# A change to a kernel

A Trainium2 kernel in raw Bass. Each change is traced through the code before it is run; then its result is given, and at the end why.

## The inputs

From the reference program:

~~~python
kernel_name = 'mk_xattn_ffn_d4_seqx_r8_a664a6'
~~~

The reference program's inputs, by name, type and shape:

~~~text
x: float32 [8, 128, 128]
ctx_1024: float32 [8, 128, 128]
mask_Bx1xSxS2_bk0: bool [8, 1, 128, 128]
L0_xattn_Wq: float32 [128, 128]
L0_xattn_Wk: float32 [128, 128]
L0_xattn_Wv: float32 [128, 128]
L0_xattn_Wo: float32 [128, 128]
L0_ffn_Ws: float32 [128, 8]
L0_ffn_bs: float32 [8]
L0_ffn_W1: float32 [8, 128, 512]
L0_ffn_b1: float32 [8, 512]
L0_ffn_W2: float32 [8, 512, 128]
L0_ffn_b2: float32 [8, 128]
L1_xattn_W_q: float32 [128, 128]
L1_xattn_W_k: float32 [128, 128]
L1_xattn_W_v: float32 [128, 128]
L1_xattn_W_proj: float32 [128, 128]
L1_xattn_b_proj: float32 [128]
L1_ffn_w_gate: float32 [384, 128]
L1_ffn_w_up: float32 [384, 128]
L1_ffn_w_down: float32 [128, 384]
L2_xattn_Wq: float32 [128, 128]
L2_xattn_bq: float32 [128]
L2_xattn_Wkv: float32 [128, 256]
L2_xattn_bkv: float32 [256]
L2_xattn_Wo: float32 [128, 128]
L2_xattn_bo: float32 [128]
L2_ffn_centroids: float32 [8, 128]
L2_ffn_ln_g: float32 [8, 128]
L2_ffn_ln_b: float32 [8, 128]
L2_ffn_W1: float32 [8, 128, 512]
L2_ffn_b1: float32 [8, 512]
L2_ffn_W2: float32 [8, 512, 128]
L2_ffn_b2: float32 [8, 128]
L3_xattn_Wq: float32 [16, 128, 8]
L3_xattn_bq: float32 [16, 8]
L3_xattn_Wk: float32 [16, 128, 8]
L3_xattn_bk: float32 [16, 8]
L3_xattn_Wv: float32 [16, 128, 8]
L3_xattn_bv: float32 [16, 8]
L3_xattn_Wo: float32 [128, 128]
L3_xattn_bo: float32 [128]
L3_ffn_routers: float32 [4, 128, 16]
L3_ffn_W1: float32 [16, 128, 512]
L3_ffn_W2: float32 [16, 512, 128]
~~~

## The kernel

This version passes the check below. Parts that the changes do not touch are left out, as marked.

~~~python
import concourse.bass as bass
from concourse import mybir
from contextlib import ExitStack
F32 = mybir.dt.float32
BF16 = mybir.dt.bfloat16
I32 = mybir.dt.int32
U32 = mybir.dt.uint32
U8 = mybir.dt.uint8
ALU = mybir.AluOpType
ACT = mybir.ActivationFunctionType
AX = mybir.AxisListType
P = 128
B = 8
D = 128
H, DH = 16, 8
ROWS = 16
HC = 8
F = 512
FC = F // P
QF = 384
QC = QF // P
E8, E16 = 8, 16
NB8 = B + E8 - 1
NB16 = B + E16 - 1
CAP = 128
NT = 4
FILL = -(2.0 ** 100)
SCALE = float(DH) ** -0.5
EPS = 1e-5
MAGIC = 1.5 * 2.0 ** 23
QMAX = 32767.0
WMAX = 7.0
TINY = 1e-12
class Link:
    def __init__(self, sem):
        self.sem, self.n, self.turn = sem, 0, 0
    def __call__(self, eng, ins):
        ins.then_inc(self.sem, 1)
        self.n += 1
        eng.wait_ge(self.sem, self.turn + self.n)
    def enter(self, i, start, per):
        self.at, self.per, self.turn = self.n, per, (i - start) * per
    def leave(self, turns):
        assert self.n - self.at == self.per, (self.n - self.at, self.per)
        self.n, self.turn = self.at + self.per * turns, 0
class Mix:
    def __init__(self, layer, kind, E, nb, before, par, xt, logits, exps, route):
        self.layer, self.kind, self.E, self.nb = layer, kind, E, nb
        self.before, self.par = before, par
        self.xt, self.logits, self.exps, self.route = xt, logits, exps, route
    def stored(self, j, p):
        return 16 * self.par[p] + 8 * (j - p)
    def all_stored(self, p):
        return 16 * (self.par[p] + (self.nb + 1 - p) // 2)
M0 = Mix(0, "gelu", E8, B, 0, (0, 0), 1, 0, 0, None)
M1 = Mix(2, "relu", E8, NB8, B, (0, 0), 5, 1, 1, 0)
MC = [Mix(3, "silu", E16, NB16, B + NB8 + NB16 * i, ((NB8 + 1) // 2 + (NB16 + 1) // 2 * i, NB8 // 2 + NB16 // 2 * i),
          7 + i, 2 + i, 1 + i, 1 + i) for i in range(NT)]
def build(nc, a, out):
    ctx = ExitStack()
    with ctx:
        def sb(name, shape, dt=F32):
            return ctx.enter_context(nc.sbuf_tensor(name, shape, dt))
        sems = {}
        def S(name):
            if name not in sems:
                sems[name] = ctx.enter_context(nc.semaphore(name))
            return sems[name]
        def due(n):
            return not (isinstance(n, int) and n <= 0)
        x = sb("x", [P, B, D])
        xn = sb("xn", [P, B, D])
        xnT = sb("xnT", [P, B * P])
        ctxT = sb("ctxT", [P, B * P])
        KT = sb("KT", [P, 2, B, P])
        Va = sb("Va", [P, B, H, DH + 1])
        Qs = sb("Qs", [P, 2, P])
        Ks = sb("Ks", [P, 2, P])
        Qa = sb("Qa", [P, 2, P])
        Mp = sb("Mp", [P, H, ROWS])
        rs = sb("rs", [P, H])
        sel = sb("sel", [P, 4, DH + 1])
        o_sb = sb("o_sb", [P, D])
        oT = sb("oT", [P, P])
        scr = sb("scr", [P, 3 * QC * B * P])
        PT = scr[:, 0:2 * HC * P].rearrange("p (c n) -> p c n", c=2)
        QT = scr[:, 2048:4096].rearrange("p (c b q) -> p c b q", c=2, b=B)
        Km = scr[:, 4096:6144].rearrange("p (c j k) -> p c j k", c=2, j=HC)
        Qm = scr[:, 6144:8192].rearrange("p (c j q) -> p c j q", c=2, j=HC)
        ind = scr[:, 8192:9216].bitcast(BF16).rearrange("p (c n) -> p c n", c=2)
        wraw = scr[:, 7168:8448].rearrange("p (n d) -> p n d", n=10)
        work = scr[0:E8, 4096:5120]
# ... lines 93 to 108 left out
        onesb = sb("onesb", [P, P], BF16)
        hmask = sb("hmask", [P, HC])
        half = sb("half", [P, B])
        stats = sb("stats", [P, B, 6])
# ... lines 113 to 145 left out
        oU = hb
        Vs = hs[:, 0:H * (DH + 1)]
        hT = sb("hT", [P, F])
        yb = sb("yb", [P, D])
# ... lines 150 to 156 left out
        xs_d = nc.dram_tensor("xs_d", (NB16 * P, D), F32, kind="Internal").ap()
        ys_d = nc.dram_tensor("ys_d", (NB16 * P, D), F32, kind="Internal").ap()
        xn_d = nc.dram_tensor("xn_d", (B * P, D), F32, kind="Internal").ap()
        acc_d = nc.dram_tensor("acc_d", (B * P, D), F32, kind="Internal").ap()
# ... lines 161 to 167 left out
        QG, QU, QV = (scr[:, QC * B * P * n:QC * B * P * (n + 1)] for n in range(3))
        psum = ctx.enter_context(nc.psum_tensor("psum", [P, 8, 512], F32))
        bank = [psum[:, n, :] for n in range(8)]
        Qmf = [Qm[:, c, :, :].rearrange("p j q -> p (j q)") for c in range(2)]
        Kmf = [Km[:, c, :, :].rearrange("p j q -> p (j q)") for c in range(2)]
        Mpf = Mp[:, :, :].rearrange("p h r -> p (h r)")
        avs = bank[6][:, 0:H * (DH + 1)].rearrange("p (h n) -> p h n", h=H)
        VB = {2: 0, 3: 1}
        OB = {1: 0, 2: 1, 3: 2}
        PAD = [("wq", 0, 0), ("wk", 0, 1), ("wq", 2, 2), ("wk", 2, 3), ("wq", 3, 4), ("wk", 3, 5)]
        def pool_rstd(pool, link, n):
            pool.wait_ge(S("var_ready"), n + 1)
            link(pool, pool.tensor_scalar(rstd[:, :], mv[:, :, 1], EPS, None, ALU.add))
            pool.tensor_tensor(rstd[:, :], rstd[:, :], half[:, :], ALU.pow).then_inc(S("rstd_ready"), 1)
        def pool_attention(pool, L):
            n0 = B * L
            def keys(i):
                if due(n0 + i):
                    pool.wait_ge(S("weights_ps1"), n0 + i)
                pool.tensor_copy(Ks[:, :, :], KT[:, :, bass.ds(i, 1), :].rearrange("p c a k -> p c (a k)")
                                 ).then_inc(S("ks_ready"), 1)
            def values(i):
                if due(n0 + i):
                    pool.wait_ge(S("av1"), n0 + i)
                pool.tensor_copy(Vs, Va[:, bass.ds(i, 1), :, :].rearrange("p a h n -> p (a h n)")
                                 ).then_inc(S("vs_ready"), 1)
            def scores_operands(i):
                if due(n0 + i):
                    pool.wait_ge(S("scores1"), n0 + i)
                pool.tensor_copy(Qs[:, :, :], QT[:, :, bass.ds(i, 1), :].rearrange("p c a k -> p c (a k)"))
                pool.tensor_tensor(Km[:, :, :, :], KT[:, :, bass.ds(i, 1), :].to_broadcast([P, 2, HC, P]),
                                   hmask[:, :].unsqueeze(1).unsqueeze(3).to_broadcast([P, 2, HC, P]), ALU.mult
                                   ).then_inc(S("qk_ready"), 1)
            pool.wait_ge(S("k_copied"), 4 * L + 4)
# ... lines 202 to 213 left out
        def act_xnT(act, m):
            for n in range(2):
                act.wait_ge(S("xnT_ps"), 2 * m + n + 1)
                act.activation(xnT[:, 512 * n:512 * n + 512], bank[n], ACT.Copy).then_inc(S("xnT_copied"), 1)
        def act_attention(act, L):
            n0 = B * L
            def copies(dst, src_sem, done, row):
                for n in range(4):
                    h, c = n // 2, n % 2
                    act.wait_ge(S(src_sem), 4 * L + n + 1)
                    act.activation(dst[:, c, 4 * h:4 * h + 4, :].rearrange("p b k -> p (b k)"), bank[4 + n],
                                   ACT.Identity, bias=bcol[:, row, c:c + 1]).then_inc(S(done), 1)
            def exp(i, c):
                act.wait_ge(S(f"weights_ps{c}"), n0 + i + 1)
                if due(n0 + i):
                    act.wait_ge(S(f"av{c}"), n0 + i)
                act.activation(PT[:, c, :], psum[:, 4:6, :].rearrange("p a n -> p (a n)"), ACT.Exp, scale=SCALE
                               ).then_inc(S(f"exp{c}"), 1)
            def copy_oT(i):
                act.wait_ge(S("oT_ps"), n0 + i + 1)
                if due(n0 + i):
                    act.wait_ge(S("proj_ps"), n0 + i)
                act.activation(oT[:, :], bank[6][:, 256:384], ACT.Copy).then_inc(S("oT_copied"), 1)
            def copy_oU(i):
                act.wait_ge(S("av1"), n0 + i + 1)
                if due(n0 + i):
                    act.wait_ge(S("avs_ps"), n0 + i)
                act.activation(oU[:, :], bank[7], ACT.Copy).then_inc(S("oU_copied"), 1)
            copies(KT, "k_ps", "k_copied", 4 + L)
            act_xnT(act, XT[L])
            copies(QT, "q_ps", "q_copied", L)
            exp(0, 0)
            exp(0, 1)
            with act.Fori(1, B) as i:
                copy_oU(i - 1)
                exp(i, 0)
                exp(i, 1)
                copy_oT(i - 1)
            copy_oU(B - 1)
            copy_oT(B - 1)
        def dve_layernorm(dve, link, n, src, dst):
            for b in range(B):
                last = dve.bn_stats(stats[:, b, :], src[:, b, :])
            link(dve, last)
            for b in range(B):
                last = dve.bn_aggr(mv[:, b, :], stats[:, b, :])
            last.then_inc(S("var_ready"), 1)
            dve.wait_ge(S("rstd_ready"), n + 1)
            for b in range(B):
                dve.tensor_scalar(dst[:, b, :], src[:, b, :], mv[:, b, 0:1], rstd[:, b:b + 1],
                                  ALU.subtract, ALU.mult).then_inc(S("xn_ready"), 1)
        def dve_attention(dve, link, L):
            n0 = B * L
            def values():
                dve.wait_ge(S("ld_bo"), 16 * 5)
                for n in range(2):
                    dve.wait_ge(S("v_ps"), 2 * L + n + 1)
                    src = bank[2 + n].rearrange("p (b h d) -> p b h d", b=4, h=H)
                    dst = Va[:, 4 * n:4 * n + 4, :, 0:DH]
                    if L in VB:
                        for b in range(4):
                            last = dve.tensor_tensor(dst[:, b], src[:, b],
                                                     bv[:, VB[L], :].rearrange("p (h d) -> p h d", h=H), ALU.add)
                    else:
                        last = dve.tensor_copy(dst, src)
                last.then_inc(S("v_copied"), 1)
                dve.wait_ge(S("q_copied"), 4 * L + 4)
                dve.memset(bank[7], 0.0).then_inc(S("bank7_clear"), 1)
            def masked_queries(i):
                dve.wait_ge(S("max_ps"), n0 + i + 1)
                link(dve, dve.tensor_tensor(Qa[:, :, :], bank[4][:, 0:256].rearrange("p (c q) -> p c q", c=2),
                                            QT[:, :, bass.ds(i, 1), :].rearrange("p c a q -> p c (a q)"), ALU.add))
                if due(n0 + i):
                    dve.wait_ge(S("weights_ps1"), n0 + i)
                for c in range(2):
                    dve.tensor_tensor(Qm[:, c, :, :], Qa[:, c, :].unsqueeze(1).to_broadcast([P, HC, P]),
                                      hmask[:, :].unsqueeze(2).to_broadcast([P, HC, P]), ALU.mult
                                      ).then_inc(S("qm_ready"), 1)
            def normalise(i):
                dve.wait_ge(S("avs_ps"), n0 + i + 1)
                link(dve, dve.reciprocal(rs[:, :].unsqueeze(2), avs[:, :, DH:DH + 1]))
                if due(n0 + i):
                    dve.wait_ge(S("oT_ps"), n0 + i)
                dve.tensor_tensor(o_sb[:, :].rearrange("p (h d) -> p h d", h=H), avs[:, :, 0:DH],
                                  rs[:, :].unsqueeze(2).to_broadcast([P, H, DH]), ALU.mult
                                  ).then_inc(S("o_ready"), 1)
            def maxima(i, c):
                raw = psum[:, 2 * c:2 * c + 2, :]
                dve.wait_ge(S(f"scores{c}"), n0 + i + 1)
                if L == 0:
                    dve.tensor_scalar(ind[:, c, :], raw.rearrange("p a n -> p (a n)"), 0.0, FILL,
                                      ALU.is_equal, ALU.mult).then_inc(S(f"zeros{c}"), 1)
                    dve.wait_ge(S(f"masked{c}"), i + 1)
                if due(n0 + i):
                    dve.wait_ge(S("max_ps"), n0 + i)
                dve.tensor_reduce(Mp[:, HC * c:HC * c + HC, DH:DH + 1],
                                  raw.rearrange("p a (j k) -> p (a j) k", j=4), AX.X, ALU.max, negate=True
                                  ).then_inc(S(f"max{c}"), 1)
            def residual(i):
                dve.wait_ge(S("proj_ps"), n0 + i + 1)
                xi = x[:, bass.ds(i, 1), :].rearrange("p a d -> p (a d)")
                ins = dve.tensor_tensor(xi, xi, bank[6][:, 384:512], ALU.add)
                if L in OB:
                    link(dve, ins)
                    ins = dve.tensor_tensor(xi, xi, bo[:, OB[L], :], ALU.add)
                ins.then_inc(S("x_res"), 1)
            values()
            maxima(0, 0)
            maxima(0, 1)
            def body(i, first=False, last=False):
                masked_queries(i)
                if not first:
                    normalise(i - 1)
                if not last:
                    maxima(i + 1, 0)
                    maxima(i + 1, 1)
                if not first:
                    residual(i - 1)
            body(0, first=True)
            with dve.Fori(1, B - 1) as i:
                link.enter(i, 1, 2 + (L in OB))
                body(i)
                link.leave(B - 2)
            body(B - 1, last=True)
            normalise(B - 1)
            residual(B - 1)
            dve.wait_ge(S("x_res"), n0 + B)
        def pe_xnT(pe, m, ready, n, each=1):
            for b in range(B):
                pe.wait_ge(S(ready), n + each * b + 1)
                ins = pe.transpose(bank[b // 4][:, P * (b % 4):P * (b % 4) + P], xn[:, b, :], ident[:, :])
                if b % 4 == 3:
                    ins.then_inc(S("xnT_ps"), 1)
        def pe_attention(pe, L):
            n0 = B * L
            if L == 1:
                pe.wait_ge(S("y_ready"), M0.nb)
            if L == 2:
                pe.wait_ge(S("x_quantised"), 2)
                pe.wait_ge(S("b1_folded"), E8)
            if L == 3:
                pe.wait_ge(S("y_ready"), M0.nb + M1.nb)
            def project(w, src, n):
                h, c = n // 2, n % 2
                return pe.matmul(bank[4 + n], w[:, L, HC * c:HC * c + HC, :].rearrange("p h r -> p (h r)"),
                                 src[:, 512 * h:512 * h + 512], start=True, stop=True)
            def scores(i, c):
                pe.wait_ge(S("qk_ready"), n0 + i + 1)
                if due(n0 + i):
                    pe.wait_ge(S(f"max{c}"), n0 + i)
                for r in range(2):
                    ins = pe.matmul(bank[2 * c + r], Qs[:, c, :], Kmf[c][:, 512 * r:512 * r + 512], start=True, stop=L > 1,
                                    skip_group_check=L < 2)
                if L == 1:
                    for r in range(2):
                        ins = pe.matmul(bank[2 * c + r].rearrange("p (j k) -> p j k", j=4), identb[:, :],
                                        fill[:, bass.ds(i, 1), :].to_broadcast([P, 4, P]),
                                        start=False, stop=True, skip_group_check=True)
                ins.then_inc(S(f"scores{c}"), 1)
            def mask_zeros(i, c):
                pe.wait_ge(S(f"zeros{c}"), i + 1)
                for r in range(2):
                    ins = pe.matmul(bank[2 * c + r], identb[:, :], ind[:, c, 512 * r:512 * r + 512],
                                    start=False, stop=True, skip_group_check=True)
                ins.then_inc(S(f"masked{c}"), 1)
            def maxima(i):
                pe.wait_ge(S("max0"), n0 + i + 1)
                pe.wait_ge(S("max1"), n0 + i + 1)
                if due(n0 + i):
                    pe.wait_ge(S("exp1"), n0 + i)
                for c in range(2):
                    ins = pe.transpose(bank[4][:, P * c:P * c + P], Mpf[:, P * c:P * c + P], ident[:, :])
                ins.then_inc(S("max_ps"), 1)
            def weights(i, c):
                pe.wait_ge(S("qm_ready"), 2 * (n0 + i) + c + 1)
                if c == 0:
                    pe.wait_ge(S("ks_ready"), n0 + i + 1)
                    if due(n0 + i):
                        pe.wait_ge(S("exp1"), n0 + i)
                else:
                    pe.wait_ge(S("exp0"), n0 + i + 1)
                for r in range(2):
                    ins = pe.matmul(bank[4 + r], Ks[:, c, :], Qmf[c][:, 512 * r:512 * r + 512], start=True, stop=L > 1,
                                    skip_group_check=L < 2)
                for r in range(2):
                    if L == 0:
                        for j in range(4):
                            k = P * (4 * r + j)
                            ins = pe.matmul(bank[4 + r][:, P * j:P * j + P], ind[:, c, k:k + P], identb[:, :],
                                            start=False, stop=True, skip_group_check=True)
                    if L == 1:
                        ins = pe.matmul(bank[4 + r].rearrange("p (j k) -> p j k", j=4),
                                        fill[:, bass.ds(i, 1), :].rearrange("p a k -> p (a k)"),
                                        identb[:, :].unsqueeze(1).to_broadcast([P, 4, P]),
                                        start=False, stop=True, skip_group_check=True)
                ins.then_inc(S(f"weights_ps{c}"), 1)
            def attend(i, c):
                pe.wait_ge(S(f"exp{c}"), n0 + i + 1)
                if c == 0:
                    pe.wait_ge(S("vs_ready"), n0 + i + 1)
                    if due(n0 + i):
                        pe.wait_ge(S("oU_copied"), n0 + i)
                for h in range(HC):
                    g, j = (HC * c + h) // 4, h % 4
                    v = (DH + 1) * (HC * c + h)
                    ins = pe.matmul(bank[7][32 * j:32 * j + DH + 1, P * g:P * g + P], Vs[:, v:v + DH + 1],
                                    PT[:, c, P * h:P * h + P], start=True, stop=True)
                ins.then_inc(S(f"av{c}"), 1)
            def turn_outputs(i):
                pe.wait_ge(S("oU_copied"), n0 + i + 1)
                if due(n0 + i):
                    pe.wait_ge(S("x_res"), n0 + i)
                for g in range(4):
                    w = 4 * (DH + 1)
                    ins = pe.matmul(bank[6][:, w * g:w * g + w], oU[:, P * g:P * g + P],
                                    sel[:, :, :].rearrange("p j n -> p (j n)"), start=True, stop=True)
                ins.then_inc(S("avs_ps"), 1)
            def out_transpose(i):
                pe.wait_ge(S("o_ready"), n0 + i + 1)
                pe.transpose(bank[6][:, 256:384], o_sb[:, :], ident[:, :]).then_inc(S("oT_ps"), 1)
            def out_project(i):
                pe.wait_ge(S("oT_copied"), n0 + i + 1)
                pe.matmul(bank[6][:, 384:512], oT[:, :], wo[:, L, :], start=True, stop=True
                          ).then_inc(S("proj_ps"), 1)
            for n in range(4):
                project(wk, ctxT, n).then_inc(S("k_ps"), 1)
            for b in range(B):
                ins = pe.matmul(bank[2 + b // 4][:, P * (b % 4):P * (b % 4) + P], ctxT[:, P * b:P * b + P],
                                wv[:, L, :], start=True, stop=True)
                if b % 4 == 3:
                    ins.then_inc(S("v_ps"), 1)
            pe_xnT(pe, XT[L], "xn_ready", XR[L])
            for n in range(4):
                pe.wait_ge(S("xnT_copied"), 2 * XT[L] + n // 2 + 1)
                pe.wait_ge(S("k_copied"), 4 * L + n + 1)
                project(wq, xnT, n).then_inc(S("q_ps"), 1)
            pe.wait_ge(S("bank7_clear"), L + 1)
            def body(i, first=False, last=False):
                maxima(i)
                if not first:
                    attend(i - 1, 1)
                weights(i, 0)
                if not first:
                    turn_outputs(i - 1)
                if not last:
                    scores(i + 1, 0)
                    scores(i + 1, 1)
                weights(i, 1)
                if not first:
                    out_transpose(i - 1)
                if L == 0 and not last:
                    mask_zeros(i + 1, 0)
                    mask_zeros(i + 1, 1)
                attend(i, 0)
                if not first:
                    out_project(i - 1)
            for c in range(2):
                scores(0, c)
            if L == 0:
                for c in range(2):
                    mask_zeros(0, c)
            body(0, first=True)
            with pe.Fori(1, B - 1) as i:
                body(i)
            body(B - 1, last=True)
            attend(B - 1, 1)
            turn_outputs(B - 1)
            out_transpose(B - 1)
            out_project(B - 1)
        def steps(eng, nb, first, last, step, link=None, per=0):
            pairs = (nb - 3) // 2
            for j in range(first, 2):
                step(j, j % 2, lambda d, j=j: 0 <= j + d < nb)
            with eng.Fori(0, pairs) as t:
                if link:
                    link.enter(t, 0, 2 * per)
                for p in range(2):
                    step(2 + 2 * t + p, p, lambda d: True)
                if link:
                    link.leave(pairs)
            for j in range(2 + 2 * pairs, last):
                step(j, j % 2, lambda d, j=j: 0 <= j + d < nb)
        def expert(eng, m, j):
            if m.kind == "gelu":
                return j
            return eng.value_load(be[0:1, bass.ds(j, 1)], min_val=0, max_val=m.E - 1)
        def pe_blocks(pe, m):
            n0 = m.before
            w1, w2 = W1[m.layer], W2[m.layer]
            def tokens(j, p):
                pe.wait_ge(S(f"gathered{p}" if m.kind == "gelu" else f"xs_ld{p}"), m.stored(j, p) + 16)
                if due(n0 + j):
                    pe.wait_ge(S("xsT_copied"), n0 + j)
                pe.transpose(bank[0][:, 0:P], xs[:, p, :], ident[:, :]).then_inc(S("xsT_ps"), 1)
            def hidden(j, p):
                e = expert(pe, m, j)
                pe.wait_ge(S("xsT_copied"), n0 + j + 1)
                pe.matmul(bank[1], xsT[:, p, :], w1[:, bass.ds(e * F, F)], start=True, stop=True
                          ).then_inc(S("h_ps"), 1)
            def transposes(j):
                pe.wait_ge(S("h_ready"), n0 + j + 1)
                if due(n0 + j):
                    pe.wait_ge(S("hT_copied"), n0 + j)
                for c in range(FC):
                    ins = pe.transpose(bank[2][:, P * c:P * c + P], hs[:, P * c:P * c + P], ident[:, :])
                ins.then_inc(S("hT_ps"), 1)
            def outputs(j):
                e = expert(pe, m, j)
                pe.wait_ge(S("hT_copied"), n0 + j + 1)
                if due(n0 + j):
                    pe.wait_ge(S("y_ready"), n0 + j)
                for c in range(FC):
                    ins = pe.matmul(bank[3][:, 0:D], hT[:, P * c:P * c + P], w2[:, bass.ds(e * F + P * c, D)],
                                    start=c == 0, stop=c == FC - 1)
                ins.then_inc(S("y_ps"), 1)
            def step(j, p, ok):
                if ok(-1):
                    transposes(j - 1)
                if ok(1):
                    tokens(j + 1, 1 - p)
                if ok(0):
                    hidden(j, p)
                if ok(-1):
                    outputs(j - 1)
            steps(pe, m.nb, -1, m.nb + 1, step)
        def act_blocks(act, m):
            n0 = m.before
            def hidden(j):
                if due(n0 + j):
                    act.wait_ge(S("hT_ps"), n0 + j)
                if m.kind == "gelu":
                    act.wait_ge(S("hb_ready"), j + 1)
                    ins = act.activation(hs[:, :], hb[:, :], ACT.Gelu_apprx_tanh)
                else:
                    act.wait_ge(S("h_ps"), n0 + j + 1)
                    ins = act.activation(hs[:, :], bank[1], ACT.Silu)
                ins.then_inc(S("h_ready"), 1)
            def outputs(j, p):
                act.wait_ge(S("y_ps"), n0 + j + 1)
                if due(m.stored(j, p)):
                    act.wait_ge(S(f"y_st{p}"), m.stored(j, p))
                act.activation(ys[:, p, :], bank[3][:, 0:D], ACT.Copy).then_inc(S("y_ready"), 1)
            def step(j, p, ok):
                if ok(0):
                    hidden(j)
                if ok(-1) and m.kind == "silu":
                    outputs(j - 1, 1 - p)
            steps(act, m.nb, -1, m.nb + 1, step)
        def dve_blocks(dve, link, m):
            n0 = m.before
            def copy_hT(j):
                dve.wait_ge(S("hT_ps"), n0 + j + 1)
                if due(n0 + j):
                    dve.wait_ge(S("y_ps"), n0 + j)
                if m.kind == "relu":
                    ins = dve.tensor_scalar(hT[:, :], bank[2], 0.0, None, ALU.max)
                else:
                    ins = dve.tensor_copy(hT[:, :], bank[2])
                ins.then_inc(S("hT_copied"), 1)
            def copy_xsT(j, p):
                dve.wait_ge(S("xsT_ps"), n0 + j + 1)
                if due(n0 + j - 1):
                    dve.wait_ge(S("h_ps"), n0 + j - 1)
                dve.tensor_copy(xsT[:, p, :], bank[0][:, 0:P]).then_inc(S("xsT_copied"), 1)
            def hidden(j):
                e = expert(dve, m, j)
                dve.wait_ge(S("h_ps"), n0 + j + 1)
                bias = b1r[:, bass.ds(e, 1), :].rearrange("p a f -> p (a f)")
                if m.kind == "gelu":
                    if due(n0 + j):
                        dve.wait_ge(S("h_ready"), n0 + j)
                    dve.tensor_tensor(hb[:, :], bank[1], bias, ALU.add).then_inc(S("hb_ready"), 1)
                else:
                    if due(n0 + j):
                        dve.wait_ge(S("hT_ps"), n0 + j)
                    dve.tensor_tensor(hs[:, :], bank[1], bias, ALU.add).then_inc(S("h_ready"), 1)
            def outputs(j, p):
# ... lines 591 to 593 left out
                if m.kind == "gelu":
# ... lines 595 to 597 left out
                    dve.tensor_scalar(ys[:, p, :], yb[:, :], rv[:, bass.ds(e, 1)], None, ALU.mult
                                      ).then_inc(S("y_ready"), 1)
                else:
                    if due(m.stored(j, p)):
                        dve.wait_ge(S(f"y_st{p}"), m.stored(j, p))
                    dve.tensor_tensor(ys[:, p, :], bank[3][:, 0:D], bias, ALU.add).then_inc(S("y_ready"), 1)
            def step(j, p, ok):
                if ok(-1):
                    copy_hT(j - 1)
                if ok(1):
                    copy_xsT(j + 1, 1 - p)
                if ok(0) and m.kind != "silu":
                    hidden(j)
                if ok(-1) and m.kind != "silu":
                    outputs(j - 1, 1 - p)
            steps(dve, m.nb, -1, m.nb + 1, step, link, int(m.kind == "gelu"))
        def sp_blocks(sp, m):
            n0 = m.before
            def load(j, p):
                if due(n0 + j - 1):
                    sp.wait_ge(S("xsT_ps"), n0 + j - 1)
                sp.dma_start(xs[:, p, :], xs_d[bass.ds(j * P, P), :]).then_inc(S(f"xs_ld{p}"), 16)
            def store(j, p):
                sp.wait_ge(S("y_ready"), n0 + j + 1)
                sp.dma_start(ys_d[bass.ds(j * P, P), :], ys[:, p, :]).then_inc(S(f"y_st{p}"), 16)
            def step(j, p, ok):
                if ok(0):
                    load(j, p)
                if ok(-4):
                    store(j - 4, p)
# ... lines 628 to 631 left out
            with sp.Fori(0, pairs) as t:
                for p in range(2):
                    step(4 + 2 * t + p, p, lambda d: True)
            for j in range(4 + 2 * pairs, m.nb + 4):
                step(j, j % 2, lambda d, j=j: 0 <= j + d < m.nb)
        def pe_logits(pe, k, router, E):
            for b in range(B):
                if b % 4 == 0:
                    pe.wait_ge(S("xnT_copied"), 2 * k.xt + b // 4 + 1)
                ins = pe.matmul(bank[4][:, E * b:E * b + E], xnT[:, P * b:P * b + P], router, start=True, stop=True)
            ins.then_inc(S("logits"), 1)
        def pe_counts(pe, k, E):
            pe.wait_ge(S("onehot"), k.route + 1)
            pe.matmul(bank[5][:, 0:B * E], tri[:, :], ohb[:, 0:B * E], start=True, stop=False)
            for b in range(B - 1):
                n = B - 1 - b
                pe.matmul(bank[5][:, E * b + E:B * E].rearrange("p (b e) -> p b e", b=n), onesb[:, :],
                          ohb[:, E * b:E * b + E].unsqueeze(1).to_broadcast([P, n, E]),
                          start=False, stop=b == B - 2)
            for b in range(B):
                ins = pe.matmul(bank[5][:, 256:256 + E], onesb[:, :], ohb[:, E * b:E * b + E],
                                start=b == 0, stop=b == B - 1)
            ins.then_inc(S("counts"), 1)
        def dve_softmax(dve, link, k, E, bias=None):
            v = lambda t: t[:, 0:B * E].rearrange("p (b e) -> p b e", b=B)
            dve.wait_ge(S("logits"), k.logits + 1)
            if bias is None:
                link(dve, dve.tensor_copy(lg[:, 0:B * E], bank[4][:, 0:B * E]))
            else:
                link(dve, dve.tensor_tensor(v(lg), v(bank[4]), bias.unsqueeze(1).to_broadcast([P, B, E]), ALU.add))
            link(dve, dve.tensor_reduce(r1[:, :].unsqueeze(2), v(lg), AX.X, ALU.max))
            dve.tensor_tensor(v(lg), v(lg), r1[:, :].unsqueeze(2).to_broadcast([P, B, E]), ALU.subtract
                              ).then_inc(S("logits_shifted"), 1)
            dve.wait_ge(S("logits_exp"), k.exps + 1)
            link(dve, dve.tensor_reduce(r1[:, :].unsqueeze(2), v(lt), AX.X, ALU.add))
            link(dve, dve.reciprocal(r1[:, :], r1[:, :]))
            return dve.tensor_tensor(v(lt), v(lt), r1[:, :].unsqueeze(2).to_broadcast([P, B, E]), ALU.mult)
        def act_softmax(act, k, E):
            act.wait_ge(S("logits_shifted"), k.exps + 1)
            act.activation(lt[:, 0:B * E], lg[:, 0:B * E], ACT.Exp).then_inc(S("logits_exp"), 1)
        def dve_route(dve, link, k, E, nb, src):
            v = lambda t: t[:, 0:B * E].rearrange("p (b e) -> p b e", b=B)
            wide = lambda t: t[:, :].unsqueeze(2).to_broadcast([P, B, E])
            over = lambda t: t[:, 0:E].unsqueeze(1).to_broadcast([P, B, E])
            link(dve, dve.tensor_reduce(wtop[:, :].unsqueeze(2), v(src), AX.X, ALU.max))
            link(dve, dve.tensor_tensor(v(lg), v(src), wide(wtop), ALU.is_equal))
            link(dve, dve.tensor_tensor(v(lg), v(lg), over(erev), ALU.mult))
            link(dve, dve.tensor_reduce(r1[:, :].unsqueeze(2), v(lg), AX.X, ALU.max))
            dve.tensor_tensor(v(ohb), v(lg), wide(r1), ALU.is_equal).then_inc(S("onehot"), 1)
            dve.wait_ge(S("counts"), k.route + 1)
            link(dve, dve.tensor_scalar(ci[:, 0:E], bank[5][:, 256:256 + E], float(P - 1), None, ALU.add))
# ... lines 683 to 687 left out
            link(dve, dve.tensor_tensor(v(lg), v(lg), v(ohb), ALU.mult))
            link(dve, dve.tensor_reduce(slotf[:, :].unsqueeze(2), v(lg), AX.X, ALU.add))
            dve.tensor_copy(slot[:, :], slotf[:, :]).then_inc(S("slots"), 1)
            link(dve, dve.tensor_tensor(jcmp[:, 0:nb, 0:E], c2[0:1, 0:E].unsqueeze(1).to_broadcast([1, nb, E]),
                                        jrow[:, 0:nb].unsqueeze(2).to_broadcast([1, nb, E]), ALU.is_le))
            link(dve, dve.tensor_reduce(bef[:, 0:nb].unsqueeze(2), jcmp[:, 0:nb, 0:E], AX.X, ALU.add))
            dve.tensor_scalar(be[:, 0:nb], bef[:, 0:nb], float(E - 1), None, ALU.min).then_inc(S("block_experts"), 1)
        def pool_scatter(pool, k, src):
            pool.wait_ge(S("slots_cleared"), 16)
            pool.wait_ge(S("slots"), k.route + 1)
            for b in range(B):
                pool.indirect_dma_start(xs_d[:, :], bass.IndirectOffsetOnAxis(slot[:, b:b + 1], 0), src[:, b, :], None
                                        ).then_inc(S("scattered"), 16)
        def pool_gather(pool, m):
            for p in range(2):
                pool.wait_ge(S(f"y_st{p}"), m.all_stored(p))
            for b in range(B):
                pool.indirect_dma_start(yg[:, b, :], None, ys_d[0:P * m.nb, :], bass.IndirectOffsetOnAxis(slot[:, b:b + 1], 0)
                                        ).then_inc(S("back"), 16)
# ... lines 707 to 719 left out
        def dve_choice(dve, link):
            dve_softmax(dve, link, M0, E8, bs8[:, :]).then_inc(S("probs"), 1)
            dve.wait_ge(S("probsT"), 1)
            link(dve, dve.tensor_copy(work[:, :], psum[0:E8, 6:8, :].rearrange("p a n -> p (a n)")))
            for r in range(CAP // 8):
                t = slice(8 * r, 8 * r + 8)
                link(dve, dve.max(top[:, 0, t], work[:, :]))
                dve.max_index(topi[:, t], top[:, 0, t], work[:, :])
                link(dve, dve.match_replace(work[:, :], top[:, 0, t], work[:, :], -1.0))
# ... lines 729 to 735 left out
            def gather(j):
                p = j % 2
                if due(j - 1):
                    pool.wait_ge(S("xsT_ps"), j - 1)
                pool.indirect_dma_start(xs[:, p, :], None, xn_d[:, :], bass.IndirectOffsetOnAxis(idx[:, j:j + 1], 0)
                                        ).then_inc(S(f"gathered{p}"), 16)
            def scatter(j):
                p = j % 2
                pool.wait_ge(S("y_ready"), j + 1)
                if due(16 * ((j + 1) // 2)):
                    pool.wait_ge(S(f"added{1 - p}"), 16 * ((j + 1) // 2))
                pool.indirect_dma_start(acc_d[:, :], bass.IndirectOffsetOnAxis(idx[:, j:j + 1], 0), ys[:, p, :], None,
                                        compute_op=ALU.add).then_inc(S(f"added{p}"), 16)
# ... lines 749 to 756 left out
        def dve_quantised_weights(dve, link):
            v = wqr[:, :, :].rearrange("p n (k i) -> p (n k) i", i=32)
            wide = lambda t: t[:, :].unsqueeze(2).to_broadcast([P, 36, 32])
            flat = wqr[:, :, :].rearrange("p n k -> p (n k)")
            dve.wait_ge(S("ld_wqr"), 48)
            link(dve, dve.tensor_reduce(wsc[:, :].unsqueeze(2), v, AX.X, ALU.max, apply_absolute_value=True))
            link(dve, dve.tensor_scalar(wsc[:, :], wsc[:, :], 1.0 / WMAX, TINY, ALU.mult, ALU.max))
            link(dve, dve.reciprocal(wrc[:, :], wsc[:, :]))
            link(dve, dve.tensor_tensor(v, v, wide(wrc), ALU.mult))
            link(dve, dve.tensor_scalar(flat, flat, WMAX, -WMAX - 1.0, ALU.min, ALU.max))
            link(dve, dve.tensor_scalar(flat, flat, MAGIC, MAGIC, ALU.add, ALU.subtract))
            dve.tensor_tensor(v, v, wide(wsc), ALU.mult).then_inc(S("wq4"), 1)
        def pe_quantised_weights(pe):
            pe.wait_ge(S("wq4"), 1)
            for n in range(3):
                for t in range(QC):
                    ins = pe.transpose(bank[4 + n][:, P * t:P * t + P], wqr[:, n, P * t:P * t + P], ident[:, :])
                ins.then_inc(S("wq4T_ps"), 1)
        def act_quantised_weights(act):
            for n in range(3):
                act.wait_ge(S("wq4T_ps"), n + 1)
                act.activation(wqT[:, n, :], bank[4 + n][:, 0:QF], ACT.Copy).then_inc(S("wq4T"), 1)
        def dve_scale(dve, link, k, unit=None):
            dve.wait_ge(S("row_max_ps"), k + 1)
            dve.tensor_reduce(qrow[:, :], bank[7][0:1, 0:P], AX.X, ALU.max).then_inc(S("max_one"), 1)
            dve.wait_ge(S("max_all_ps"), k + 1)
            if unit is None:
                link(dve, dve.tensor_scalar(am[:, 6:7], bank[7][:, P:P + 1], 1.0, None, ALU.mult))
            else:
                link(dve, dve.tensor_scalar(am[:, 6:7], bank[7][:, P:P + 1], unit, None, ALU.mult))
            dst = qs[:, k, :] if k < 3 else qo[:, k - 3, :]
            link(dve, dve.tensor_scalar(dst[:, 0:1], am[:, 6:7], 1.0 / QMAX, TINY, ALU.mult, ALU.max))
            link(dve, dve.reciprocal(dst[:, 1:2], dst[:, 0:1]))
            if unit is not None:
                link(dve, dve.tensor_scalar(dst[:, 1:2], dst[:, 1:2], unit, None, ALU.mult))
            return dst
        def pe_scale(pe, k):
            pe.wait_ge(S("row_max"), k + 1)
            pe.transpose(bank[7][0:1, 0:P], am[:, 6:7], ident[:, :]).then_inc(S("row_max_ps"), 1)
            pe.wait_ge(S("max_one"), k + 1)
            pe.matmul(bank[7][:, P:P + 1], ones[0:1, :], qrow[:, :], start=True, stop=True
                      ).then_inc(S("max_all_ps"), 1)
        def dve_row_max(dve, t):
            dve.tensor_reduce(am[:, 6:7], t, AX.X, ALU.max, apply_absolute_value=True).then_inc(S("row_max"), 1)
        def to_integers(eng, link, t, r):
            link(eng, eng.tensor_scalar(t, t, r, QMAX, ALU.mult, ALU.min))
            link(eng, eng.tensor_scalar(t, t, -QMAX - 1.0, MAGIC, ALU.max, ALU.add))
        def dve_quantised(dve, link):
            flat = xn[:, :, :].rearrange("p b d -> p (b d)")
# ... lines 806 to 810 left out
            for which, t in enumerate((QG, QU)):
                for n in range(6):
                    dve.wait_ge(S("gu_copied"), 6 * which + n + 1)
                    piece = t.rearrange("p (t n) -> p t n", t=QC)[:, n % 3, 512 * (n // 3):512 * (n // 3) + 512]
                    last = dve.tensor_reduce(am[:, n:n + 1], piece, AX.X, ALU.max, apply_absolute_value=True)
                link(dve, last)
                dve.tensor_reduce(am[:, 6:7], am[:, 0:6], AX.X, ALU.max).then_inc(S("row_max"), 1)
                q = dve_scale(dve, link, 1 + which)
                if which == 0:
                    to_integers(dve, link, QG, q[:, 1:2])
                    dve.tensor_scalar(QG, QG, MAGIC, q[:, 0:1], ALU.subtract, ALU.mult).then_inc(S("gate_q"), 1)
                else:
                    dve.engine_nop().then_inc(S("up_scale"), 1)
            dve.wait_ge(S("sigmoid"), 1)
            link(dve, dve.tensor_scalar(QV, QV, 65536.0, MAGIC, ALU.mult, ALU.add))
            link(dve, dve.tensor_scalar(QV, QV, MAGIC, MAGIC + 65535.0, ALU.max, ALU.min))
            link(dve, dve.scalar_tensor_tensor(QV, QV, MAGIC, QG, ALU.subtract, ALU.mult))
            dve_row_max(dve, QV)
# ... lines 829 to 841 left out
        def pool_quantised(pool, link):
            pool.wait_ge(S("up_scale"), 1)
            to_integers(pool, link, QU, qs[:, 2, 1:2])
            pool.tensor_scalar(QU, QU, MAGIC, qs[:, 2, 0:1], ALU.subtract, ALU.mult).then_inc(S("up_q"), 1)
            pool.wait_ge(S("b1_folded_ps"), E8)
            for e in range(E8):
                w = W1[2][:, F * e:F * e + F]
                pool.tensor_scalar(w, w, lnT[:, 0, e:e + 1], None, ALU.mult).then_inc(S("w1_folded"), 1)
        def act_quantised(act):
            for which, t in enumerate((QG, QU)):
                for n in range(6):
                    act.wait_ge(S("gu_ps"), 6 * which + n + 1)
                    piece = t.rearrange("p (t n) -> p t n", t=QC)[:, n % 3, 512 * (n // 3):512 * (n // 3) + 512]
                    act.activation(piece, bank[n], ACT.Copy).then_inc(S("gu_copied"), 1)
            act.wait_ge(S("gate_q"), 1)
            act.activation(QV, QG, ACT.Sigmoid).then_inc(S("sigmoid"), 1)
            for e in range(E8):
                act.wait_ge(S("b1_folded_ps"), e + 1)
                act.activation(b1r[:, e, :], bank[6], ACT.Copy).then_inc(S("b1_folded"), 1)
        def pe_quantised(pe):
# ... lines 862 to 866 left out
            for which in range(2):
                for n in range(6):
                    if which:
                        pe.wait_ge(S("gu_copied"), n + 1)
                    pe.matmul(bank[n], wqT[:, which, P * (n % 3):P * (n % 3) + P],
                              xnT[:, 512 * (n // 3):512 * (n // 3) + 512], start=True, stop=True
                              ).then_inc(S("gu_ps"), 1)
            pe_scale(pe, 1)
            pe_scale(pe, 2)
            for e in range(E8):
# ... lines 877 to 879 left out
                w = slice(F * e, F * e + F)
                pe.matmul(bank[6], lnT[:, 1, e:e + 1].to_broadcast([P, P]), W1[2][:, w], start=True, stop=False)
                pe.matmul(bank[6], ident[0:E8, e:e + 1].to_broadcast([E8, P]), b8[:, :], start=False, stop=True
                          ).then_inc(S("b1_folded_ps"), 1)
            pe_scale(pe, 3)
# ... lines 885 to 893 left out
        def dve_top(dve, link):
            dve.wait_ge(S("xn_ready"), 6 * B)
            dve_layernorm(dve, link, 6, xn, xn2)
            dve.wait_ge(S("logits"), M1.logits + 1)
            link(dve, dve.tensor_copy(lt[:, 0:B * E8], bank[4][:, 0:B * E8]))
            dve_route(dve, link, M1, E8, NB8, lt)
            dve_blocks(dve, link, M1)
            link(dve, dve.tensor_tensor(x[:, :, :], x[:, :, :], xn[:, :, :], ALU.add))
            dve.wait_ge(S("back"), 16 * B)
            link(dve, dve.tensor_tensor(x[:, :, :], x[:, :, :], yg, ALU.add))
        def pe_top(pe):
            pe_xnT(pe, 5, "xn_ready", 5 * B)
            pe_logits(pe, M1, rw[:, 1, :], E8)
            pe_counts(pe, M1, E8)
            pe.wait_ge(S("block_experts"), 1)
            pe.wait_ge(S("w1_folded"), E8)
            pe_blocks(pe, M1)
        def pool_top(pool, link):
            pool_rstd(pool, link, 6)
            pool.wait_ge(S("xn_ready"), 7 * B)
            pool_scatter(pool, M1, xn2)
            pool_gather(pool, M1)
        def dve_chain(dve, link, k):
# ... lines 917 to 922 left out
            w = wtop[:, :].unsqueeze(2).to_broadcast([P, B, D])
            if k is not MC[-1]:
                dve.tensor_tensor(xn[:, :, :], yg, w, ALU.mult).then_inc(S("chain_ready"), 1)
            else:
                link(dve, dve.tensor_tensor(yg, yg, w, ALU.mult))
                dve.tensor_tensor(x[:, :, :], x[:, :, :], yg, ALU.add).then_inc(S("x_final"), 1)
        def pe_chain(pe, k, i):
            if i == 0:
                pe.wait_ge(S("ld_rw16"), 16)
                pe_xnT(pe, k.xt, "xn_ready", 8 * B)
            else:
                pe_xnT(pe, k.xt, "chain_ready", i - 1, each=0)
            pe_logits(pe, k, rw16[:, i, :], E16)
            pe_counts(pe, k, E16)
            pe.wait_ge(S("block_experts"), k.route + 1)
            if i == 0:
                pe.wait_ge(S("ld_e3"), 16 * 17)
            pe_blocks(pe, k)
        block = ctx.enter_context(nc.Block())
        @block.sync
        def _(sp):
# ... lines 944 to 965 left out
            sp.wait_ge(S("brow_clear"), 2)
            hd = lambda ap: ap.rearrange("(a h d) -> a h d", a=1, d=DH)
            for n, ap in ((2, hd(a["L2_xattn_bq"])), (6, hd(a["L2_xattn_bkv"][0:D])),
                          (3, a["L3_xattn_bq"].rearrange("h (a d) -> a h d", a=1)),
                          (7, a["L3_xattn_bk"].rearrange("h (a d) -> a h d", a=1))):
                sp.dma_start(brow[0:1, n, :, 0:DH], ap).then_inc(S("ld_brow"), 16)
            sp.dma_start(bv[:, 0, :], row(a["L2_xattn_bkv"][D:2 * D]).to_broadcast([P, D])).then_inc(S("ld_bo"), 16)
            sp.dma_start(bv[:, 1, :], a["L3_xattn_bv"].rearrange("h (a d) -> a (h d)", a=1).to_broadcast([P, D])
# ... lines 974 to 1020 left out
        def _(pool):
            link = Link(S("pool_step"))
            pool.memset(brow[:, :, :, :], 0.0).then_inc(S("brow_clear"), 1)
            pool.wait_ge(S("brow_clear"), 1)
            pool.memset(brow[:, 4:8, :, DH:DH + 1], 1.0).then_inc(S("brow_clear"), 1)
            pool.memset(ident[:, :], 0.0)
            pool.memset(tri[:, :], 1.0)
# ... lines 1028 to 1032 left out
            pool.memset(hT[:, :], 0.0).then_inc(S("zero"), 1)
            pool.memset(Mp[:, :, :], 0.0)
            pool.memset(Va[:, :, :, DH:DH + 1], 1.0)
            pool.memset(wq[:, :, :, :], 0.0)
            link(pool, pool.memset(wk[:, :, :, :], 0.0))
# ... lines 1038 to 1040 left out
            link(pool, pool.affine_select(out=hmask[:, :], in_=hmask[:, :], compare_op=ALU.is_ge, fill=0.0, base=0,
                                          pattern=[[-ROWS, HC]], channel_multiplier=1))
            link(pool, pool.affine_select(out=ident[:, :], in_=ident[:, :], compare_op=ALU.not_equal, fill=1.0,
                                          base=0, pattern=[[-1, P]], channel_multiplier=1))
            link(pool, pool.affine_select(out=sel[:, :, :], in_=sel[:, :, :], compare_op=ALU.not_equal, fill=1.0,
                                          base=0, pattern=[[-32, 4], [-1, DH + 1]], channel_multiplier=1))
            link(pool, pool.affine_select(out=hmask[:, :], in_=hmask[:, :], compare_op=ALU.is_ge, fill=0.0,
                                          base=ROWS - 1, pattern=[[ROWS, HC]], channel_multiplier=-1))
            pool.tensor_copy(identb[:, :], ident[:, :]).then_inc(S("consts"), 1)
            pool.tensor_scalar(erev[:, :], iot[:, 0:E16], -1.0, float(E16), ALU.mult, ALU.add)
            link(pool, pool.tensor_copy(jrow[:, :], iot[0:1, :]))
            pool.wait_ge(S("ld_w"), 16 * len(PAD))
            for name, layer, n in PAD:
                dst = (wq if name == "wq" else wk)[:, layer, :, 0:DH]
                last = pool.tensor_copy(dst, wraw[:, n, :].rearrange("p (h d) -> p h d", h=H))
            last.then_inc(S("w_pad"), 1)
            for L in range(4):
                pool_rstd(pool, link, XL[L])
# ... lines 1059 to 1071 left out
        def _(act):
# ... lines 1073 to 1083 left out
            for L in range(4):
# ... lines 1085 to 1091 left out
                if L == 3:
                    for k in MC:
                        if k is not MC[0]:
                            act_xnT(act, k.xt)
                        act_softmax(act, k, E16)
                        act_blocks(act, k)
        @block.vector
        def _(dve):
            link = Link(S("dve_step"))
            dve.wait_ge(S("wt_ps"), 1)
            for n, dst in enumerate((wq[:, 1, :, 0:DH], wk[:, 1, :, 0:DH])):
                dve.tensor_copy(dst, bank[3][:, P * n:P * n + P].rearrange("p (h d) -> p h d", h=H))
            dve.tensor_copy(wv[:, 1, :], bank[3][:, 2 * P:3 * P])
            dve.tensor_copy(wo[:, 1, :], bank[3][:, 3 * P:4 * P]).then_inc(S("wt_copied"), 1)
            dve.wait_ge(S("ld_mask"), 16)
            dve.tensor_scalar(fill[:, :, :], mask8[:, :, :], 1.0, -FILL, ALU.subtract, ALU.mult
                              ).then_inc(S("fill_ready"), 1)
            dve_quantised_weights(dve, link)
# ... lines 1110 to 1126 left out
        def _(pe):
# ... lines 1128 to 1143 left out
            for n in range(8):
                for c in range(2):
                    ins = pe.matmul(bank[2][:, 2 * n + c:2 * n + c + 1],
                                    brow[0:1, n, HC * c:HC * c + HC, :].rearrange("p h r -> p (h r)"),
                                    ones[0:1, 0:1], start=True, stop=True)
            ins.then_inc(S("bcol_ps"), 1)
            pe.wait_ge(S("ctx_copied"), 2)
# ... lines 1151 to 1171 left out
XL = [0, 2, 4, 7]
XT = [0, 2, 4, 6]
XR = [0, 16, 32, 56]
_OUT = (B, P, D)
def kernel(**inputs):
# ... lines 1177 to 1181 left out
    for name in inputs:
        v = _np.ascontiguousarray(inputs[name])
        arrays[f"in_{name}"] = v
        args[name] = nc.dram_tensor(f"in_{name}", v.shape, mybir.dt.from_np(v.dtype), kind="ExternalInput").ap()
    out = nc.dram_tensor("out_0", _OUT, F32, kind="ExternalOutput").ap()
    build(nc, args, out)
    r = _run(nc, [arrays], core_ids=[0])
    return r.results[0]["out_0"]
~~~

## The check

Each version is built for the chip and then run in the instruction-level simulator with its race detector on. The run must end, and the outputs must be finite and agree with the reference within bounds. A version can fail by a data race, a semaphore race, a deadlock, NaN or inf, wrong values, a read of memory that it has not written, or a refusal by the build. The simulator fills memory that was never written with NaN and refuses most reads of bytes that still belong to an earlier tile.

## Change 1, to the kernel above

~~~diff
--- before.py
+++ after.py
@@ -297,18 +297,26 @@
                 dve.tensor_tensor(o_sb[:, :].rearrange("p (h d) -> p h d", h=H), avs[:, :, 0:DH],
                                   rs[:, :].unsqueeze(2).to_broadcast([P, H, DH]), ALU.mult
                                   ).then_inc(S("o_ready"), 1)
-            def maxima(i, c):
-                raw = psum[:, 2 * c:2 * c + 2, :]
-                dve.wait_ge(S(f"scores{c}"), n0 + i + 1)
+            def raw(c):
+                return psum[:, 2 * c:2 * c + 2, :]
+            def zeros(i):
+                for c in range(2):
+                    dve.wait_ge(S(f"scores{c}"), n0 + i + 1)
+                    dve.tensor_scalar(ind[:, c, :], raw(c).rearrange("p a n -> p (a n)"), 0.0, FILL,
+                                      ALU.is_equal, ALU.mult).then_inc(S(f"zeros{c}"), 1)
+            def maxima(i):
                 if L == 0:
-                    dve.tensor_scalar(ind[:, c, :], raw.rearrange("p a n -> p (a n)"), 0.0, FILL,
-                                      ALU.is_equal, ALU.mult).then_inc(S(f"zeros{c}"), 1)
-                    dve.wait_ge(S(f"masked{c}"), i + 1)
-                if due(n0 + i):
-                    dve.wait_ge(S("max_ps"), n0 + i)
-                dve.tensor_reduce(Mp[:, HC * c:HC * c + HC, DH:DH + 1],
-                                  raw.rearrange("p a (j k) -> p (a j) k", j=4), AX.X, ALU.max, negate=True
-                                  ).then_inc(S(f"max{c}"), 1)
+                    zeros(i)
+                for c in range(2):
+                    if L == 0:
+                        dve.wait_ge(S(f"masked{c}"), i + 1)
+                    else:
+                        dve.wait_ge(S(f"scores{c}"), n0 + i + 1)
+                    if due(n0 + i):
+                        dve.wait_ge(S("max_ps"), n0 + i)
+                    dve.tensor_reduce(Mp[:, HC * c:HC * c + HC, DH:DH + 1],
+                                      raw(c).rearrange("p a (j k) -> p (a j) k", j=4), AX.X, ALU.max, negate=True
+                                      ).then_inc(S(f"max{c}"), 1)
             def residual(i):
                 dve.wait_ge(S("proj_ps"), n0 + i + 1)
                 xi = x[:, bass.ds(i, 1), :].rearrange("p a d -> p (a d)")
@@ -318,15 +326,13 @@
                     ins = dve.tensor_tensor(xi, xi, bo[:, OB[L], :], ALU.add)
                 ins.then_inc(S("x_res"), 1)
             values()
-            maxima(0, 0)
-            maxima(0, 1)
+            maxima(0)
             def body(i, first=False, last=False):
                 masked_queries(i)
                 if not first:
                     normalise(i - 1)
                 if not last:
-                    maxima(i + 1, 0)
-                    maxima(i + 1, 1)
+                    maxima(i + 1)
                 if not first:
                     residual(i - 1)
             body(0, first=True)
@@ -451,6 +457,8 @@
             def body(i, first=False, last=False):
                 maxima(i)
                 if not first:
+                    if L > 0:
+                        attend(i - 1, 0)
                     attend(i - 1, 1)
                 weights(i, 0)
                 if not first:
@@ -458,13 +466,15 @@
                 if not last:
                     scores(i + 1, 0)
                     scores(i + 1, 1)
+                    if L == 0:
+                        mask_zeros(i + 1, 0)
                 weights(i, 1)
                 if not first:
                     out_transpose(i - 1)
-                if L == 0 and not last:
-                    mask_zeros(i + 1, 0)
-                    mask_zeros(i + 1, 1)
-                attend(i, 0)
+                if L == 0:
+                    if not last:
+                        mask_zeros(i + 1, 1)
+                    attend(i, 0)
                 if not first:
                     out_project(i - 1)
             for c in range(2):
@@ -476,6 +486,8 @@
             with pe.Fori(1, B - 1) as i:
                 body(i)
             body(B - 1, last=True)
+            if L > 0:
+                attend(B - 1, 0)
             attend(B - 1, 1)
             turn_outputs(B - 1)
             out_transpose(B - 1)
~~~

### Trace

**Step 1. The hunks, in order.**
- DVE `raw(c)`: the view of PSUM banks 2c and 2c+1 becomes a helper.
- DVE `zeros(i)`: new. For c = 0, then 1, it waits `scores{c}`, writes `ind[:, c, :]` and increments `zeros{c}`.
- DVE `maxima(i)`: with L == 0 it calls `zeros(i)` first. Then, per c, it waits `masked{c}` (L == 0) or `scores{c}` (otherwise), waits `max_ps`, and reduces into `Mp`.
- DVE call sites: the pairs `maxima(i, 0)`, `maxima(i, 1)` become one call.
- PE body: with L > 0, `attend(i - 1, 0)` comes just before `attend(i - 1, 1)`.
- PE body: with L == 0, `mask_zeros(i + 1, 0)` moves ahead of `weights(i, 1)`. `mask_zeros(i + 1, 1)` and `attend(i, 0)` keep their place.
- PE tail: with L > 0, `attend(B - 1, 0)` is added before `attend(B - 1, 1)`.

**Step 2. `raw(c)` and counts.** The view has the same bounds as before. DVE `link` calls per trip are one in `masked_queries`, one in `normalise`, and one in `residual` when L is in OB. That matches `link.enter(i, 1, 2 + (L in OB))`, so the assertion in `leave` holds.

**Step 3. Deadlock for L == 0, start and first trip.** PE issues scores(0,0), scores(0,1), mask_zeros(0,0), mask_zeros(0,1). DVE runs zeros(0): scores0 >= 1 gives zeros0 = 1, and scores1 >= 1 gives zeros1 = 1. Then it waits masked0 >= 1 and masked1 >= 1. Both masks can run, so max0 and max1 reach 1 and PE maxima(0) goes on.

In body(0), PE runs maxima(0), weights(0,0), scores(1,0), scores(1,1), mask_zeros(1,0), weights(0,1), mask_zeros(1,1), attend(0,0). DVE runs masked_queries(0), then zeros(1), which needs scores0 >= 2 and scores1 >= 2. Both scores are issued before the new wait `zeros0 >= 2`, so PE is released.

weights(0,1) waits `exp0 >= 1`, which ACT gives after weights_ps0 = 1; for i = 0 `due(0)` is false, so no av0 wait stands in the way. DVE then waits masked0 >= 2, which comes before weights(0,1), and masked1 >= 2, which comes after it. No cycle appears among the printed waits.

**Step 4. Does dropping the scores wait before the reduce matter for L == 0?** `masked{c}` is incremented by PE after its scores matmuls, and `zeros(i)` already waited `scores{c}`. The reduce therefore sees finished, masked banks. The wait is implied.

**Step 5. PSUM banks under the new order, L == 0.** mask_zeros(1,0) writes banks 0 and 1 after zeros0 = 2, meaning DVE has finished reading them. DVE may at that time be reading banks 2 and 3 for zeros1. The PSUM page of the Trainium skill puts collisions at the same bank and quadrant; these banks differ. mask_zeros(1,1) waits `zeros1` before touching banks 2 and 3. Clean.

**Step 6. Who still reads `ind` when `zeros(i + 1)` overwrites it?** `ind` has one slot per c, with no buffering over i. Its readers are mask_zeros(i, c) and also, for L == 0, weights(i, c): `ind[:, c, k:k + P]`.

For c = 0: the writer waits scores0 >= i + 2. scores(i + 1, 0) is issued after weights(i, 0) on PE. The TensorE page of the Trainium skill says matmuls complete in program order, so weights(i, 0) has finished reading `ind[:, 0]`. That slot is safe.

For c = 1: the writer waits only `scores1 >= i + 2`. On PE the order in body(i) is scores(i + 1, 1), mask_zeros(i + 1, 0), then weights(i, 1). The awaited increment comes before the reader of `ind[:, 1]`.

**Step 7. Did the earlier code order that pair, and does anything still do so?** In the earlier code DVE wrote `ind[:, 1]` only after `dve.wait_ge(S(f"masked{c}"), i + 1)` of the c = 0 call. mask_zeros(i + 1, 0) stood after weights(i, 1) on PE, so masked0 carried the ordering. Both halves are now gone: DVE no longer waits masked0 between the two writes, and masked0 fires before weights(i, 1).

The other DVE waits ahead of the write, with i = 0:
- `max_ps >= 1`: PE maxima(0), before weights(0,1).
- `weights_ps1` in `masked_queries(0)`: not due for i = 0; for i it is `>= i`, which covers weights(i - 1, 1) only.
- scores0 >= 2 and scores1 >= 2: both before weights(0,1).

For a middle trip, i = 3, `normalise(2)` adds avs_ps >= 3 from turn_outputs(2), issued after weights(3,0) and before scores(4, ·). It too precedes weights(3,1). The last overwriting trip is i = 6, with zeros(7) against weights(6,1), and is the same. The body with i = 7 has no next block.

From the reader's side, weights(0,1) waits `qm_ready >= 2` and `exp0 >= 1`. qm_ready comes from DVE before the write, and exp0 comes from ACT. Neither orders the read before or after the DVE write of `ind[:, 1]`. mask_zeros(1,0) just ahead waits zeros0 only, not zeros1.

So DVE writes `ind[:, 1, :]` for block i + 1 while PE may still have to read block i's indicators there, with nothing ordering them. weights(i, 1) must also sit through the Exp on ACT, so the overwrite can readily land first, and the mask of the wrong block would then be added. That is a write-after-read race on SBUF, from the first trip.

**Step 8. The L > 0 move of `attend(i, 0)`.** exp(i, 0) waits `av0 >= n0 + i`; attend(i - 1, 0) is now issued in body(i) after maxima(i), which waits `exp1 >= n0 + i`. exp(i - 1, 1) needs weights_ps1 and av1 of earlier blocks, not av0 of block i - 1. weights(i, 1) waits exp0 >= n0 + i + 1, issued after attend(i - 1, 0). No cycle.

For L = 1, body(1): attend(0,0) waits exp0 >= 9, vs_ready >= 9, oU_copied >= 8. The tail supplies attend(7,0), so av0 gains 8 per layer. `PT[:, 0]` is rewritten only after av0, and bank 7 only after `oU_copied`; copy_oU waits av1, later than av0 on PE.

The order in which the Pool calls keys, values and operands is left out; av1, which `values` waits on, keeps its place relative to scores and weights.

**Step 9. Weighing.** The L > 0 part holds on the printed lines. The L == 0 part splits `ind[:, 1]` from its last reader. The race is present on every trip with a next block, and the race detector should meet it in layer 0, before any comparison of values; wrong values would be the consequence. The forecast is a data race on `ind` between DVE's `zeros(i + 1)` and PE's `weights(i, 1)`.

Verdict before the run: it fails with a data race (chance of passing: 3 in 100).

### Result

The version failed with a data race.

~~~text
RaceCondition: Single-core race (core 0)
WRITE(scr) without proper synchronization with prior op READ(scr) which is PE instruction #93, but this WRITE is only synchronized with PE instructions through #88.
Prior Instruction I-3652 :  PE Matmult out=[dt.float32@psum_set+2048:[[4096, 128], [1, 128]]] in=[dt.bfloat16@identb_set:[[128, 128], [1, 128]], dt.bfloat16@scr_set+17408:[[18432, 128], [1, 128]]] start_tensor_calc=False stop_tensor_calc=True tile_size=(128, 128) tile_position=(0, 0) 
Current Instruction I-1833 : DVE TensorScalarPtr wait:S[scores1]>=2 out=[dt.bfloat16@scr_set+17408:[[18432, 128], [1, 1024]]] in=[dt.float32@psum_set+1024:[[4096, 128], [1, 1024]], 0, -1267650600228229400000000000000] op0=AluOpType.is_equal reverse0=False op1=AluOpType.mult reverse1=False apply_transpose=False is_tensor_scalar_addr=False is_scalar_tensor_tensor=False is_tensor_tensor_scan=False negate_second_output=False  update:S[zeros1]++1
~~~

## Trying a fix

Step 7 found it. The WRITE(scr) of I-1833, waiting `scores1` >= 2, is `zeros(1)` on `ind[:, 1]`; I-3652, PE #93, is `weights(0, 1)`, past #88. A repair owes that write a wait for `weights_ps1`; placed there, both PE and DVE reorderings survive.

~~~diff
--- before.py
+++ after.py
@@ -303,4 +303,6 @@
                 for c in range(2):
                     dve.wait_ge(S(f"scores{c}"), n0 + i + 1)
+                    if c == 1 and due(n0 + i):
+                        dve.wait_ge(S("weights_ps1"), n0 + i)
                     dve.tensor_scalar(ind[:, c, :], raw(c).rearrange("p a n -> p (a n)"), 0.0, FILL,
                                       ALU.is_equal, ALU.mult).then_inc(S(f"zeros{c}"), 1)
~~~

`zeros(i + 1)` now waits `weights_ps1` >= i + 1, which follows the last read of `ind[:, 1]`. The risk is a deadlock: before `weights(i, 1)`, PE needs zeros0, `qm_ready` and `exp0`; DVE supplies zeros0 and `qm_ready` before the new wait, and ACT needs only earlier `av0`. The next `weights_ps1` increment needs a later `qm_ready`, so the count does not race. The L > 0 order has not yet been exercised, a small remaining risk. Chance of passing: 92 in 100.

The patched version passed the check.

The run confirms that the `weights_ps1` wait cures the race, though the patched version was not run on a chip. "ACT needs only earlier `av0`" is false: `exp(i, 0)` also waits `weights_ps0` and stands behind `copy_oU(i - 1)`; PE issues what these need first, so they close no cycle. The try's list for PE is also short: `scores(i + 1, c)` waits `max{c}`, which DVE gives earlier, and `qk_ready`, and `weights(i, 0)` waits `ks_ready`. The order of Pool's calls that give the last two is left out, so for them the passing run is the evidence. `zeros1` loses its overlap with that Exp, and the c = 0 reduce waits too. That reduce could instead stand before the new wait and the c = 1 `ind` write, since `masked0` no longer depends on `weights(i, 1)`.

## Why change 1 failed

A slot that another compute engine reads may be overwritten only when the write is ordered after its last reader, by a wait on that reader's own increment or on one ordered behind it. The rule rests on engines being ordered by semaphores alone, with matmuls completing in program order (TensorE page of the Trainium skill). Before the change, DVE's `masked0` wait, with `mask_zeros(i + 1, 0)` behind `weights(i, 1)`, gave that order. A chip can be harmed too (not run): DVE can overwrite while PE waits for the Exp.

The trace in hindsight. Steps 6 and 7 decided it, and both hold: step 6 on the place of the awaited increment, step 7 on the lost ordering and the remaining DVE waits. Recounted: `qm_ready >= 2`, `max_ps >= 1`, `avs_ps >= 3`, and for L = 1 `exp0 >= 9` and `oU_copied >= 8` all hold, as does `av0` gaining 8 per layer. Step 8's part on Pool's call order rested on left-out lines, and it said so. The patched version keeps the L > 0 move of `attend(i, 0)` and passes, which settles that doubt for the simulator. The run showed no second fault.

To carry over. When a wait is moved or dropped from a writer of a single-slot buffer, or its increment is moved ahead of a reader on the in-order engine, list every reader of each slot. Then check that a remaining awaited increment, on a compute instruction of that engine, is issued with or after the last of them, here `weights(i, 1)` as well as `mask_zeros`.
